# A change to a kernel

A Trainium2 kernel in raw Bass. Each change is traced through the code before it is run; then its result is given, and at the end why.

## The kernel

This version passes the check below. Parts that the changes do not touch are left out, as marked.

~~~python
import concourse.bass as bass
from concourse import mybir
F32 = mybir.dt.float32
F32R = mybir.dt.float32r
BF16 = mybir.dt.bfloat16
I32 = mybir.dt.int32
U32 = mybir.dt.uint32
ALU = mybir.AluOpType
ACT = mybir.ActivationFunctionType
AX = mybir.AxisListType.X
P = 128
NG = 64
GG = 4
N = NG // GG
GW = GG * P
E0 = 6
# ... lines 17 to 22 left out
MASKED = -5.0e9
LIFT = 2.0 ** 120
# ... lines 25 to 35 stand in the diff
        eng.wait_ge(sem, value)
def settle(eng, sem, value=1):
    eng.wait_ge(sem, value)
def cols(g):
    return bass.ds(g * GW, GW)
# ... lines 41 to 44 left out
def norm_stage(nc, name):
# ... lines 46 to 54 left out
    st["shift"] = nc.alloc_sbuf_tensor(name + "_shift", [P, GG], F32)
# ... lines 56 to 63 left out
        last = v.bn_stats(st["stats"][:, t, :], src(t))
# ... lines 65 to 69 left out
        last = v.bn_aggr(st["mv"][:, t, :], st["stats"][:, t, :])
    last.then_inc(st["var_ready"], 1)
def norm_root(st, p, eps, minus_half, g, rstd_used):
    p.wait_ge(st["var_ready"], g + 1)
    p.tensor_tensor(st["vare"][:, :], st["mv"][:, :, 1], eps[:, :], ALU.add).then_inc(st["vare_ready"], 1)
    p.wait_ge(st["vare_ready"], g + 1)
    need(p, rstd_used, g)
    p.tensor_tensor(st["rstd"][:, :], st["vare"][:, :], minus_half[:, :], ALU.pow).then_inc(st["rstd_ready"], 1)
# ... lines 78 to 86 left out
        last = a.activation(dst(t), src(t), ACT.Identity, bias=st["shift"][:, t:t + 1],
                            scale=st["rstd"][:, t:t + 1])
    last.then_inc(st["xn_ready"], 1)
def norm_apply(st, v, dst, src, g):
    v.wait_ge(st["rstd_ready"], g + 1)
    for t in range(GG):
        last = v.tensor_scalar(dst(t), src(t), st["mv"][:, t, 0:1], st["rstd"][:, t:t + 1],
                               ALU.subtract, ALU.mult)
    last.then_inc(st["xn_ready"], 1)
# ... lines 96 to 105 left out
    def sb(what, cols=GW, dt=F32):
        return nc.alloc_sbuf_tensor(name + "_" + what, [P, cols], dt)
    def sem(what):
        return nc.alloc_semaphore(name + "_" + what)
# ... lines 110 to 131 left out
    st["wh_ready"] = sem("wh_ready")
    st["split_step"] = sem("split_step")
# ... lines 134 to 144 left out
    st["y_ready"] = sem("y_ready")
# ... lines 146 to 148 left out
    st["x_ready"] = sem("x_ready")
# ... lines 150 to 154 left out
def attn_pe_transpose_x(st, pe, ident, src, g, source_ready, value):
    pe.wait_ge(source_ready, value)
    need(pe, st["y_ready"], g)
    for t in range(GG):
        last = pe.transpose(st["bank"][:, t * P:(t + 1) * P], src[:, t * P:(t + 1) * P], ident[:, :])
    last.then_inc(st["xT_done"], 1)
def attn_pe_project(st, pe, g):
    pe.wait_ge(st["xT_ready"], g + 1)
    for t in range(GG):
        last = pe.matmul(st["part"](t)[:, 0:WIDE], st["xT"][:, t * P:(t + 1) * P], st["wc"][:, :],
                         start=True, stop=True, skip_group_check=True)
    last.then_inc(st["wh_done"], 1)
# ... lines 167 to 175 left out
        last = pe.matmul(st["bank"][:, t * P:(t + 1) * P], spread[:, 1, t, :], st["rows"][:, :], start=False,
                         stop=True, skip_group_check=True)
    last.then_inc(st["z_done"], 1)
def attn_pe_transpose_probs(st, pe, ident, g):
    pe.wait_ge(st["pr_ready"], g + 1)
    for t in range(GG):
        last = pe.transpose(st["bank"][:, t * P:(t + 1) * P], st["pr"][:, t * P:(t + 1) * P], ident[:, :])
    last.then_inc(st["prT_done"], 1)
# ... lines 184 to 187 left out
        last = pe.matmul(st["part"](t)[:, 0:P + 1], st["prT"][:, s], st["wh"][:, t, 0:P + 1],
                         start=True, stop=True, skip_group_check=True)
    last.then_inc(st["agg_done"], 1)
def attn_act_xT(st, a, g):
    a.wait_ge(st["xT_done"], g + 1)
    need(a, st["wh_done"], g)
    a.activation(st["xT"][:, :], st["bank"][:, :], ACT.Copy).then_inc(st["xT_ready"], 1)
# ... lines 195 to 198 left out
def attn_act_z(st, a, g):
    a.wait_ge(st["z_done"], g + 1)
    need(a, st["elu_ready"], g)
    a.activation(st["lk"][:, :], st["bank"][:, :], ACT.Copy).then_inc(st["z_ready"], 1)
# ... lines 203 to 208 left out
        last = a.activation(st["pr"][:, s], st["lk"][:, s], ACT.Exp, bias=st["nm"][:, t:t + 1])
    last.then_inc(st["pr_ready"], 1)
def attn_act_prT(st, a, g):
    a.wait_ge(st["prT_done"], g + 1)
    need(a, st["x_ready"], g)
    a.activation(st["prT"][:, :], st["bank"][:, :], ACT.Copy).then_inc(st["prT_ready"], 1)
def attn_act_elu(st, a, g):
    a.wait_ge(st["y_ready"], g + 1)
    a.activation(st["lk"][:, :], st["y"][:, :], ACT.Exp).then_inc(st["yexp_ready"], 1)
    a.wait_ge(st["yexp_ready"], g + 1)
    a.activation(st["lk"][:, :], st["lk"][:, :], ACT.Relu, bias=1.0, scale=-1.0).then_inc(st["yneg_ready"], 1)
# ... lines 220 to 234 left out
def attn_dve_y(st, v, g):
    v.wait_ge(st["agg_done"], g + 1)
    v.reciprocal(st["rsum"][:, :], st["parts"][:, :, 0]).then_inc(st["rsum_ready"], 1)
    v.wait_ge(st["rsum_ready"], g + 1)
    v.tensor_tensor(tiles(st["y"][:, :]), st["parts"][:, :, 1:P + 1], per_tile(st["rsum"][:, :]), ALU.mult)\
        .then_inc(st["y_ready"], 1)
def attn_dve_elu(st, v, g):
    v.wait_ge(st["yneg_ready"], g + 1)
    v.scalar_tensor_tensor(st["prT"][:, :], st["lk"][:, :], -1.0, st["y"][:, :], ALU.mult, ALU.max)\
        .then_inc(st["elu_ready"], 1)
# ... lines 245 to 247 left out
    p.tensor_tensor(part_of(st, 0), scores_of(st), zero[:, :, :], ALU.add).then_inc(st["split_step"], 1)
# ... lines 249 to 254 left out
def attn_pool_residual(st, p, x, src, const_ready, g):
    settle(p, const_ready)
    p.wait_ge(st["elu_ready"], g + 1)
    p.tensor_tensor(x[:, cols(g)], src, st["prT"][:, :], ALU.add).then_inc(st["x_ready"], 1)
def build(nc, A, out):
    def sb(name, shape, dt=F32):
        return nc.alloc_sbuf_tensor(name, shape, dt)
    def sem(name):
        return nc.alloc_semaphore(name)
# ... lines 264 to 270 stand in the diff
    x = sb("x", [P, NG * P])
    shift3 = sb("shift3", [P, NG])
    rstd3 = sb("rstd3", [P, NG])
    xnT3 = sb("xnT3", [P, NG * P])
    xin = sb("xin", [P, 2, GW])
    xe = sb("xe", [P, 2, GW])
    mask = sb("mask", [P, NG * P], BF16)
    adj_in = sb("adj_in", [P, 2, GW], I32)
    ident = sb("ident", [P, P])
    identb = sb("identb", [P, P], BF16)
    ones = sb("ones", [P, P])
    minus_half = sb("minus_half", [P, GG])
# ... lines 283 to 289 stand in the diff
    at0 = attn_stage(nc, "at0", b_at0, at0_parts)
    at1 = attn_stage(nc, "at1", b_at1, at1_parts)
    rn = norm_stage(nc, "route")
    pn = norm_stage(nc, "pool")
    r_xn = sb("r_xn", [P, GW])
    p_xn = sb("p_xn", [P, GW])
# ... lines 296 to 300 left out
    rh = sb("rh", [RH + 1, GW])
# ... lines 302 to 316 stand in the diff
    lg = sb("lg", [P, GG, E0])
    lgmx = sb("lgmx", [P, GG])
    lgd = sb("lgd", [P, GG, E0])
    pe0 = sb("pe0", [P, GG, E0])
# ... lines 321 to 326 left out
    pd = sb("pd", [P, GG, E0])
    pq = sb("pq", [P, GG, E0])
# ... lines 329 to 338 stand in the diff
    br = sb("br", [NG, E1])
# ... lines 340 to 352 left out
    b1row = sb("b1row", [P, E1, FC * P], BF16)
# ... lines 354 to 359 stand in the diff
    down_bank = [[bank[2], bank[3]], [bank[6], bank[7]]]
    res = [at0["xT"], at0["prT"]]
    xb = [at1["xT"], at0["y"]]
    sm = [at1["y"], at1["lk"]]
    fin = [at1["pr"], at1["prT"]]
    x_loaded = sem("x_loaded")
    xin_loaded = sem("xin_loaded")
    adj_loaded = sem("adj_loaded")
    small_loaded = sem("small_loaded")
    early_loaded = sem("early_loaded")
    late_loaded = sem("late_loaded")
    const_step = sem("const_step")
# ... lines 372 to 375 left out
    wc_done = sem("wc_done")
# ... lines 377 to 382 stand in the diff
    r_xnT_done = sem("r_xnT_done")
# ... lines 384 to 388 left out
    lg_ready = sem("lg_ready")
# ... lines 390 to 403 stand in the diff
    xnT3_ready = sem("xnT3_ready")
# ... lines 405 to 422 left out
    scaled_ready = sem("scaled_ready")
# ... lines 424 to 430 stand in the diff
            body(i, i)
        with eng.Fori(3, N - 4, 2) as i:
            body(i, 3)
# ... lines 434 to 440 left out
    def live(stage, i0, shift=0):
        return 0 <= i0 + LEAD[stage] + shift < N
    def newest(i, i0, stage):
        lead = LEAD[stage] + 1
        if isinstance(i, int):
            return max(0, min(i + lead, N))
        return i + lead
    with nc.Block() as block:
        @block.sync
        def _(sp):
# ... lines 451 to 462 left out
            def load(g, par):
# ... lines 464 to 473 left out
                need(sp, adj_loaded, 16 * g)
                need(sp, mask_ready, g - 1)
                sp.dma_start(tiles(adj_in[:, par, :]), ag[g] if isinstance(g, int) else
# ... lines 477 to 488 stand in the diff
            sp.wait_ge(brow_zero, 3)
            cut = E1 * FC * P
            sp.dma_start(b1row[0:3, :, :].rearrange("q e f -> q (e f)"), br_dram[:, 0:cut]).then_inc(brow_loaded, 16)
            sp.dma_start(b2row[0:3, :, :].rearrange("q e f -> q (e f)"), br_dram[:, cut:]).then_inc(brow_loaded, 16)
# ... lines 493 to 503 left out
            with sp.Fori(2, N - 1, 2) as g:
                load_w1(g, 0)
# ... lines 506 to 511 stand in the diff
            p.wait_ge(const_step, 3)
            for m in (ident, identb):
                p.affine_select(out=m[:, :], in_=m[:, :], compare_op=ALU.not_equal, fill=1.0, base=0,
                                pattern=[[-1, P]], channel_multiplier=1).then_inc(const_ready, 1)
            p.affine_select(out=centre[:, :], in_=centre[:, :], compare_op=ALU.not_equal, fill=1.0 - 1.0 / P, base=0,
                            pattern=[[-1, P]], channel_multiplier=1).then_inc(const_ready, 1)
# ... lines 518 to 527 left out
            for q in range(3):
                p.wait_ge(spread_step, 3 + q)
                p.affine_select(out=spread[:, :, :, :].rearrange("p w t d -> p (w t) d"),
                                in_=spread[:, :, :, :].rearrange("p w t d -> p (w t) d"),
                                compare_op=ALU.not_equal, fill=1.0, base=-q,
# ... lines 533 to 570 stand in the diff
                    g = i - 2
                    norm_root(pn, p, eps, minus_half, g, pn["xn_ready"])
                    norm_shift(pn, p, minus_one, g)
                    p.tensor_copy(rstd3[:, bass.ds(g * GG, GG)], pn["rstd"][:, :])
                    p.wait_ge(pn["shift_step"], 2 * g + 2)
                    p.tensor_copy(shift3[:, bass.ds(g * GG, GG)], pn["shift"][:, :])
# ... lines 577 to 582 stand in the diff
            p.wait_ge(late_loaded, LATE)
# ... lines 584 to 606 left out
        def _(a):
            with nc.allow_non_contiguous_dma(reason="bias columns, once"):
# ... lines 609 to 611 left out
                a.dma_start(h1[:, :, :].rearrange("p a f -> p (a f)")[:, 0:E0 * P],
                            A["L0_ffn_expert_w1"].rearrange("e d h -> d e h")).then_inc(early_loaded, 16)
                a.dma_start(h2[:, 0, 0:RH], A["L0_ffn_router_w1"]).then_inc(early_loaded, 16)
                a.dma_start(rb1[:, :], A["L0_ffn_router_b1"].unsqueeze(1)).then_inc(small_loaded, 16)
                a.dma_start(rw2[0:RH, :], A["L0_ffn_router_w2"]).then_inc(small_loaded, 16)
# ... lines 617 to 628 stand in the diff
                a.activation(h2[:, e % 2, :], b_h2[:, :], ACT.Relu, bias=b2[:, e:e + 1]).then_inc(h2_ready, 1)
            def relu1(n, e):
                a.wait_ge(l1_done, n + 1)
                a.activation(h1[:, e % 2, :], b_h1[:, :], ACT.Relu, bias=b1[:, e:e + 1]).then_inc(h1_ready, 1)
            def x_tile(g):
                return lambda t: x[:, bass.ds(g * GW + t * P, P)]
            def buf_tile(buf):
                return lambda t: buf[:, t * P:(t + 1) * P]
            def pooled(g):
# ... lines 638 to 644 stand in the diff
                run = live("experts", i0)
                if i0 == -LEAD["route"]:
                    a.wait_ge(small_loaded, SMALL)
                    a.wait_ge(split_step, 4)
                attn0, attn1, route, pool = (live(k, i0) for k in ("attn0", "attn1", "route", "pool"))
# ... lines 650 to 721 stand in the diff
                a.activation(dst, src, ACT.Exp).then_inc(head_act, 1)
# ... lines 723 to 759 left out
        def _(v):
# ... lines 761 to 769 left out
            def split_w1():
# ... lines 771 to 773 left out
                v.tensor_copy(rw1h[:, :], h2[:, 0, 0:RH]).then_inc(split_step, 1)
                v.wait_ge(split_step, 2)
                v.tensor_tensor(w1l[:, :], raw, w1h[:, :].bitcast(F32), ALU.subtract).then_inc(split_step, 1)
                v.tensor_tensor(rw1l[:, :], h2[:, 0, 0:RH], rw1h[:, :].bitcast(F32), ALU.subtract)\
# ... lines 778 to 800 stand in the diff
            def buf_tile(buf):
                return lambda t: buf[:, t * P:(t + 1) * P]
            def make_mask(g, par):
# ... lines 804 to 814 stand in the diff
                v.tensor_copy(lg[:, :, :], b_misc[:, 0:GG * E0].rearrange("p (t e) -> p t e", t=GG))\
                    .then_inc(lg_ready, 1)
                v.wait_ge(lg_ready, g + 1)
# ... lines 818 to 847 left out
            def route_weights(g):
# ... lines 849 to 851 left out
                v.scalar_tensor_tensor(pqs[:, :, :].rearrange("p t e -> p (t e)"), rank[:, :], 2.0,
                                       pq[:, :, :].rearrange("p t e -> p (t e)"), ALU.is_lt, ALU.mult)\
                    .then_inc(route_step, 1)
                v.wait_ge(route_step, base + 11)
                v.tensor_reduce(qsum[:, :], pqs[:, :, :], AX, ALU.add).then_inc(route_step, 1)
# ... lines 857 to 876 stand in the diff
                v.wait_ge(br_step, 1)
                v.tensor_tensor(brrest[:, :], brsrc[:, :], brpart[:, 0, :], ALU.subtract).then_inc(br_step, 1)
# ... lines 879 to 882 left out
            def measure(st, g, source_ready, value, src=None):
                settle(v, const_ready)
                v.wait_ge(source_ready, value)
                need(v, st["var_ready"], g)
                norm_measure(st, v, src or x_tile(g), g, st["xn_ready"] if st in (rn, pn) else st["rstd_ready"])
            def body(i, i0):
# ... lines 889 to 960 stand in the diff
            count = [0]
# ... lines 962 to 1039 left out
        def _(pe):
# ... lines 1041 to 1053 left out
            def layer1(n, g, par, e):
# ... lines 1055 to 1057 left out
                pe.matmul(b_h1[:, :], w1h[:, ws], xnTl[:, par, :], start=False, stop=True)\
                    .then_inc(l1_done, 1)
            def layer2(n, e):
# ... lines 1061 to 1075 stand in the diff
                    s = slice(t * P, (t + 1) * P)
# ... lines 1077 to 1091 stand in the diff
                last.then_inc(r_xnT_done, 1)
            def route_hidden(g, par):
# ... lines 1094 to 1099 left out
            def route_logits(g):
                pe.wait_ge(rh_ready, g + 1)
                for t in range(GG):
                    last = pe.matmul(b_misc[:, t * E0:(t + 1) * E0], rh[:, t * P:(t + 1) * P], rw2[:, :],
                                     start=True, stop=True)
                last.then_inc(lg_done, 1)
# ... lines 1106 to 1117 stand in the diff
                attn0, attn1, route, pool = (live(k, i0) for k in ("attn0", "attn1", "route", "pool"))
                par = i0 % 2
                n = i * E0
                if i0 == -LEAD["attn0"]:
                    pe.wait_ge(spread_step, 6)
                    pe.wait_ge(ones_ready, 2)
# ... lines 1124 to 1199 stand in the diff
                    pe.wait_ge(xnTl_ready, i + 2)
# ... lines 1201 to 1211 stand in the diff
            pe.wait_ge(late_loaded, LATE)
            pe.wait_ge(xnT3_ready, N)
            pe.matmul(b_misc[0:NG, 0:E1], msum[:, :], wr[:, :], start=True, stop=True).then_inc(head_pe, 1)
# ... lines 1215 to 1290 left out
~~~

## The check

Each version is built for the chip and then run in the instruction-level simulator with its race detector on. The run must end, and the outputs must be finite and agree with the reference within bounds. A version can fail by a data race, a semaphore race, a deadlock, NaN or inf, wrong values, a read of memory that it has not written, or a refusal by the build. The simulator fills memory that was never written with NaN and refuses most reads of bytes that still belong to an earlier tile. The race detector takes semaphore waits and drains, with what follows from them, as order. Queue order serves between TensorE's matmuls and transposes, except in the row-tile case below; on another engine it does not order a compute instruction's write after an earlier compute instruction's read, whatever the distance. It also counts as data races, when nothing orders them, two engines on one PSUM bank and 32-partition quadrant, reads included; two matmuls from different row tiles of one tiling mode into one bank and quadrant; and two Pool instructions in which different Q7 cores both read or both write the same 16 partitions, the cores being counted from each operand's start partition. A wait on an engine's compute instruction covers its earlier compute instructions. Most reads of SBUF or PSUM bytes last written under another tensor's name are refused, padding included.

## Change 1, to the kernel above

~~~diff
--- before.py
+++ after.py
@@ -25,11 +25,12 @@
 JUST_BELOW = -1e-30
 CAPACITY = float(-(-NG * P * 5 // (4 * E1)))
 SLOTS = 6
-ROUTE = 18
+ROUTE = 14
 SLOT = 2 * GG
 STRIDE = 172
 WIDE = P + 2
-KW = 9 * E0
+KW = GG * E0
+KB = 64 + KW
 LEAD = {"norm0": 3, "attn0": 2, "route": 1, "experts": 0, "attn1": -1, "pool": -2}
 def need(eng, sem, value):
     if not isinstance(value, int) or value > 0:
@@ -264,7 +265,7 @@
     bank = [nc.alloc_psum_tensor("bank%d" % b, [P, GW], F32)[:, :] for b in range(4)]
     wide = nc.alloc_psum_tensor("wide", [P, 4 * GW], F32)
     bank += [wide[:, b * GW:(b + 1) * GW] for b in range(4)]
-    b_h2, b_h1, b_out, b_wts, b_at0, b_parts, b_at1, b_misc = bank
+    b_h2, b_h1, b_out, b_pool, b_at0, b_parts, b_at1, b_misc = bank
     at0_parts = wide[:, 0:GG * STRIDE]
     at1_parts = wide[:, 2 * GW - P - 40:2 * GW - P - 40 + GG * STRIDE]
     const_ready = sem("const_ready")
@@ -283,7 +284,6 @@
     minus_one = sb("minus_one", [P, GG])
     eps = sb("eps", [P, GG])
     level = sb("level", [P, E0, E0])
-    pick = sb("pick", [KW, E0, P], BF16)
     centre = sb("centre", [P, P])
     spread = sb("spread", [P, 2, GG, P], BF16)
     zero = sb("zero", [P, GG, 2])
@@ -302,15 +302,19 @@
     rw2 = sb("rw2", [RH + 1, E0])
     w1h = sb("w1h", [P, E0 * P], F32R)
     w1l = sb("w1l", [P, E0 * P], F32R)
-    rowpart = sb("rowpart", [KW, 3])
+    tilemark = sb("tilemark", [P, GG, P // GG], BF16)
+    rowtile = sb("rowtile", [P, GG])
     w2 = sb("w2", [P, E0, P])
     w3 = sb("w3", [P, E0, P])
     b1 = sb("b1", [P, E0])
     b2 = sb("b2", [P, E0])
-    b3 = sb("b3", [KW, P])
-    b3r = sb("b3r", [KW, 2, P])
-    b3a = sb("b3a", [KW, 3, P], BF16)
-    b3p = sb("b3p", [KW, P], BF16)
+    b3 = sb("b3", [KB, P])
+    b3h = sb("b3h", [KB, P], F32R)
+    b3l = sb("b3l", [KB, P])
+    b3x = sb("b3x", [KB, GG, P], F32R)
+    wrow = sb("wrow", [KW, P])
+    wrows = sb("wrows", [KB, P], F32R)
+    wide_w = sb("wide_w", [P, E0, GW])
     h1 = sb("h1", [P, 2, GW])
     h2 = sb("h2", [P, 2, GW])
     h2w = sb("h2w", [P, 2, GW])
@@ -329,10 +333,7 @@
     pqs = sb("pqs", [P, GG, E0])
     qsum = sb("qsum", [P, GG])
     qrc = sb("qrc", [P, GG])
-    wgt = sb("wgt", [P, GG, E0])
-    wr1 = sb("wr1", [P, GG, E0])
-    wparts = sb("wparts", [P, GG, 3, 3, E0], BF16)
-    wpT = sb("wpT", [KW, 2, GW], BF16)
+    wgt = sb("wgt", [P, E0, GG])
     W2 = sb("W2", [P, E1, FF])
     msum = sb("msum", [P, NG])
     wr = sb("wr", [P, E1])
@@ -354,6 +355,7 @@
     b2row = sb("b2row", [P, E1, P], BF16)
     onesb = sb("onesb", [P, P], BF16)
     w1c = mask[:, :].bitcast(F32).rearrange("p (s k f) -> p s k f", s=SLOT, k=2)
+    w_dram = nc.dram_tensor("w_scratch", (2, E0, GW), F32).ap()
     br_dram = nc.dram_tensor("br_scratch", (3, (E1 * FC + E1) * P), BF16).ap()
     hid = [at0["lk"], at0["pr"], p_xn, w2[:, 0:GG, :].rearrange("p a d -> p (a d)")]
     up_bank = [bank[0], bank[1], bank[4], bank[5]]
@@ -377,6 +379,7 @@
     wc_ready = sem("wc_ready")
     spread_step = sem("spread_step")
     level_ready = sem("level_ready")
+    b3_zero = sem("b3_zero")
     ones_ready = sem("ones_ready")
     split_step = sem("split_step")
     mask_ready = sem("mask_ready")
@@ -390,14 +393,17 @@
     route_step = sem("route_step")
     pe0_ready = sem("pe0_ready")
     pq_ready = sem("pq_ready")
-    wpT_done = sem("wpT_done")
-    wpT_ready = sem("wpT_ready")
+    wrow_done = sem("wrow_done")
+    wrow_ready = sem("wrow_ready")
+    wrow_high = sem("wrow_high")
+    wrow_low = sem("wrow_low")
+    w_stored = sem("w_stored")
+    w_loaded = [sem("w_loaded%d" % e) for e in range(E0)]
     l1_done = sem("l1_done")
     l2_done = sem("l2_done")
     l3_done = sem("l3_done")
     h1_ready = sem("h1_ready")
     h2_ready = sem("h2_ready")
-    wb_done = sem("wb_done")
     h2w_ready = sem("h2w_ready")
     x_experts_ready = sem("x_experts_ready")
     p_xnT_done = sem("p_xnT_done")
@@ -424,7 +430,7 @@
     fin_ready = sem("fin_ready")
     stored = [sem("stored%d" % q) for q in range(2)]
     EARLY = 16 * 6
-    SMALL = 16 * 16
+    SMALL = 16 * 19
     LATE = 16 * 8
     def rounds(eng, body):
         for i in range(-3, 3):
@@ -477,12 +483,28 @@
                              ag[bass.ds(g, 1)].rearrange("a p t d -> p (a t) d")).then_inc(adj_loaded, 16)
             sp.dma_start(at0["w"][:, 0:P], A["L0_gnn_W"]).then_inc(early_loaded, 16)
             sp.dma_start(at1["w"][:, 0:P], A["L1_gnn_W"]).then_inc(early_loaded, 16)
+            def weights(g, par):
+                settle(sp, const_ready)
+                need(sp, h2w_ready, (g - 1) * E0 + 1)
+                settle(sp, const_ready)
+                sp.wait_ge(wrow_ready, g + 1)
+                sp.dma_start(w_dram[par].rearrange("e (t p) -> (e t) p", p=P), wrow[:, :]).then_inc(w_stored, 16)
+                settle(sp, const_ready)
+                sp.wait_ge(w_stored, 16 * g + 16)
+                for e in range(E0):
+                    if e > 0:
+                        settle(sp, const_ready)
+                        need(sp, h2w_ready, (g - 1) * E0 + e + 1)
+                    sp.dma_start(wide_w[:, e, :], w_dram[par, e].partition_broadcast(P)).then_inc(w_loaded[e], 16)
             load(0, 0)
             load(1, 1)
             load_late()
-            with sp.Fori(2, N - 1, 2) as g:
-                load(g, 0)
-                load(g + 1, 1)
+            def body(i, i0):
+                if i0 >= 2 - LEAD["norm0"] and live("norm0", i0):
+                    load(i + 3, (i0 + 1) % 2)
+                if live("route", i0):
+                    weights(i + 1, (i0 + 1) % 2)
+            rounds(sp, body)
             sp.wait_ge(br_step, 4)
             sp.dma_start(br_dram.rearrange("q (a p) -> a q p", p=P), brpart[:, :, :]).then_inc(br_stored, 16)
             sp.wait_ge(br_stored, 16)
@@ -506,6 +528,7 @@
                 load_w1(g + 1, 1)
         @block.gpsimd
         def _(p):
+            p.memset(b3[:, :], 0.0).then_inc(b3_zero, 1)
             p.memset(ident[:, :], 0.0).then_inc(const_step, 1)
             p.memset(identb[:, :], 0.0).then_inc(const_step, 1)
             p.memset(centre[:, :], -1.0 / P).then_inc(const_step, 1)
@@ -533,38 +556,26 @@
                                 pattern=[[-16, 2 * GG], [0, P]], channel_multiplier=1).then_inc(spread_step, 1)
             def later_constants():
                 p.memset(level[:, :, :], JUST_BELOW).then_inc(const_step, 1)
-                p.memset(pick[:, :, :], 0.0).then_inc(const_step, 1)
-                p.memset(rowpart[:, :], 1.0).then_inc(const_step, 1)
+                p.memset(tilemark[:, :, :], 0.0).then_inc(const_step, 1)
+                p.memset(wrows[:, :].bitcast(F32), 0.0).then_inc(const_step, 1)
                 p.wait_ge(const_step, 6)
                 p.affine_select(out=level[:, :, :], in_=level[:, :, :], compare_op=ALU.is_gt, fill=0.0, base=0,
                                 pattern=[[1, E0], [-1, E0]], channel_multiplier=0).then_inc(level_ready, 1)
-                p.affine_select(out=rowpart[:, :], in_=rowpart[:, :], compare_op=ALU.is_ge, fill=0.0, base=0,
-                                pattern=[[-3 * E0, 3]], channel_multiplier=1).then_inc(const_step, 1)
-                p.wait_ge(const_step, 7)
-                p.affine_select(out=rowpart[:, :], in_=rowpart[:, :], compare_op=ALU.is_ge, fill=0.0,
-                                base=3 * E0 - 1, pattern=[[3 * E0, 3]], channel_multiplier=-1)\
+                p.affine_select(out=tilemark[:, :, :], in_=tilemark[:, :, :], compare_op=ALU.not_equal, fill=1.0,
+                                base=0, pattern=[[-1, GG], [-GG, P // GG]], channel_multiplier=1)\
                     .then_inc(const_step, 1)
-                for q in range(3):
-                    p.wait_ge(const_step, 8 + q)
-                    p.affine_select(out=pick[:, :, :], in_=pick[:, :, :], compare_op=ALU.not_equal, fill=1.0,
-                                    base=-q * E0, pattern=[[-1, E0], [0, P]], channel_multiplier=1)\
-                        .then_inc(const_step, 1)
                 p.memset(onesb[:, :], 1.0).then_inc(brow_zero, 1)
                 p.memset(b1row[:, :, :], 0.0).then_inc(brow_zero, 1)
                 p.memset(b2row[:, :, :], 0.0).then_inc(brow_zero, 1)
             def body(i, i0):
-                if live("attn0", i0, -1):
-                    attn_pool_residual(at0, p, x, x[:, cols(i + 1)], const_ready, i + 1)
+                if live("attn0", i0):
+                    attn_pool_split(at0, p, zero, i + 2)
                 if live("route", i0):
                     norm_root(rn, p, eps, minus_half, i + 1, rn["xn_ready"])
-                if live("attn0", i0):
-                    attn_pool_split(at0, p, zero, i + 2)
                 if live("attn1", i0):
                     norm_root(at1["norm"], p, eps, minus_half, i - 1, at1["wh_ready"])
                 if live("attn1", i0, -1):
                     attn_pool_residual(at1, p, x, xe[:, i0 % 2, :], const_ready, i - 2)
-                if live("norm0", i0):
-                    norm_root(at0["norm"], p, eps, minus_half, i + 3, at0["wh_ready"])
                 if live("attn1", i0):
                     attn_pool_split(at1, p, zero, i - 1)
                 if live("pool", i0):
@@ -577,6 +588,10 @@
                     settle(p, const_ready)
                     need(p, p_xnT_done, g)
                     norm_apply_pool(pn, p, p_xn[:, :], x[:, cols(g)], const_ready, g)
+                if live("norm0", i0):
+                    norm_root(at0["norm"], p, eps, minus_half, i + 3, at0["wh_ready"])
+                if live("attn0", i0):
+                    attn_pool_residual(at0, p, x, x[:, cols(i + 2)], const_ready, i + 2)
                 if i0 == -LEAD["attn0"]:
                     later_constants()
             rounds(p, body)
@@ -617,12 +632,14 @@
                 a.dma_start(rw2[RH:RH + 1, :], A["L0_ffn_router_b2"].unsqueeze(0)).then_inc(small_loaded, 16)
                 a.dma_start(b1[:, :], A["L0_ffn_expert_b1"].rearrange("e p -> p e")).then_inc(small_loaded, 16)
                 a.dma_start(b2[:, :], A["L0_ffn_expert_b2"].rearrange("e p -> p e")).then_inc(small_loaded, 16)
-                for q in range(9):
-                    a.dma_start(b3[q * E0:(q + 1) * E0, :], A["L0_ffn_expert_b3"]).then_inc(small_loaded, 16)
                 a.dma_start(w2[:, :, :], A["L0_ffn_expert_w2"].rearrange("e d h -> d e h"))\
                     .then_inc(small_loaded, 16)
                 a.dma_start(w3[:, :, :], A["L0_ffn_expert_w3"].rearrange("e d h -> d e h"))\
                     .then_inc(small_loaded, 16)
+                a.wait_ge(b3_zero, 1)
+                for q in range(3):
+                    for t in range(GG):
+                        a.dma_start(b3[32 * q + t:32 * q + KW:GG, :], A["L0_ffn_expert_b3"]).then_inc(small_loaded, 16)
             def relu2(n, e):
                 a.wait_ge(l2_done, n + 1)
                 need(a, h2w_ready, n - 1)
@@ -638,7 +655,7 @@
                 a.wait_ge(p_xnT_done, g + 1)
                 for t in range(GG):
                     m = bass.ds(g * GG + t, 1)
-                    last = a.activation(xnT3[:, bass.ds(g * GW + t * P, P)], b_misc[:, t * P:(t + 1) * P],
+                    last = a.activation(xnT3[:, bass.ds(g * GW + t * P, P)], b_pool[:, t * P:(t + 1) * P],
                                         ACT.Copy, accum_out=msum[:, m])
                 last.then_inc(xnT3_ready, 1)
             def body(i, i0):
@@ -650,72 +667,74 @@
                 n = i * E0
                 if live("attn1", i0, -1):
                     attn_act_prT(at1, a, i - 2)
-                if attn0:
-                    attn_act_xT(at0, a, i + 2)
                 if run:
                     relu2(n, 0)
-                if live("pool", i0, -1):
-                    pooled(i - 3)
-                if run:
                     relu1(n + 1, 1)
-                if run:
-                    relu2(n + 1, 1)
-                if live("attn1", i0, -1):
-                    attn_act_elu(at1, a, i - 2)
-                if run:
-                    relu1(n + 2, 2)
                 if attn0:
                     attn_act_rows(at0, a, i + 2)
-                if attn1:
-                    attn_act_xT(at1, a, i - 1)
-                if run:
-                    relu2(n + 2, 2)
-                if attn0:
-                    attn_act_z(at0, a, i + 2)
-                if run:
-                    relu1(n + 3, 3)
                 if route:
                     g = i + 1
                     a.wait_ge(r_xnT_done, g + 1)
                     need(a, l1_done, (g - 1) * E0)
                     a.activation(xnTh[:, (i0 + 1) % 2, :], b_misc[:, :], ACT.Copy).then_inc(xnTh_ready, 1)
                 if run:
-                    relu2(n + 3, 3)
+                    relu2(n + 1, 1)
+                if live("attn1", i0, -1):
+                    attn_act_elu(at1, a, i - 2)
                 if attn0:
-                    attn_act_exp(at0, a, i + 2)
-                if run:
-                    relu1(n + 4, 4)
+                    attn_act_z(at0, a, i + 2)
+                if run:
+                    relu1(n + 2, 2)
+                if attn1:
+                    attn_act_xT(at1, a, i - 1)
+                if run:
+                    relu2(n + 2, 2)
                 if route:
                     g = i + 1
                     a.wait_ge(rh_done, g + 1)
                     need(a, lg_done, g)
                     a.activation(rh[0:RH, :], b_misc[0:RH, :], ACT.Relu, bias=rb1[:, :]).then_inc(rh_ready, 1)
+                if run:
+                    relu1(n + 3, 3)
+                if attn0:
+                    attn_act_exp(at0, a, i + 2)
+                if run:
+                    relu2(n + 3, 3)
+                if attn0:
+                    attn_act_prT(at0, a, i + 2)
+                if run:
+                    relu1(n + 4, 4)
+                if route:
+                    a.wait_ge(route_step, ROUTE * (i + 1) + 2)
+                    a.activation(pe0[:, :, :], lgd[:, :, :], ACT.Exp).then_inc(pe0_ready, 1)
                 if attn1:
                     attn_act_rows(at1, a, i - 1)
-                if attn0:
-                    attn_act_prT(at0, a, i + 2)
                 if run:
                     relu2(n + 4, 4)
+                    relu1(n + 5, 5)
                 if attn1:
                     attn_act_z(at1, a, i - 1)
-                if run:
-                    relu1(n + 5, 5)
-                if route:
-                    a.wait_ge(route_step, ROUTE * (i + 1) + 2)
-                    a.activation(pe0[:, :, :], lgd[:, :, :], ACT.Exp).then_inc(pe0_ready, 1)
+                if route:
+                    a.wait_ge(route_step, ROUTE * (i + 1) + 7)
+                    a.activation(pq[:, :, :], pd[:, :, :], ACT.Exp).then_inc(pq_ready, 1)
+                if attn0:
+                    attn_act_elu(at0, a, i + 2)
+                if pool:
+                    pooled(i - 2)
+                if live("attn0", i0, 1):
+                    attn_act_xT(at0, a, i + 3)
                 if run:
                     relu2(n + 5, 5)
+                if live("experts", i0, 1):
+                    relu1(n + 6, 0)
                 if attn1:
                     attn_act_exp(at1, a, i - 1)
                 if route:
-                    a.wait_ge(route_step, ROUTE * (i + 1) + 7)
-                    a.activation(pq[:, :, :], pd[:, :, :], ACT.Exp).then_inc(pq_ready, 1)
-                if live("experts", i0, 1):
-                    relu1(n + 6, 0)
-                if attn0:
-                    attn_act_elu(at0, a, i + 2)
+                    g = i + 1
+                    a.wait_ge(wrow_ready, g + 1)
+                    a.activation(wrows[0:KW, :], wrow[:, :], ACT.Copy).then_inc(wrow_high, 1)
+                    a.activation(wrows[64:KB, :], wrow[:, :], ACT.Copy).then_inc(wrow_high, 1)
             rounds(a, body)
-            pooled(N - 1)
             for at, dst, src in ((3, hd[:, 3, :], hd[:, 1, :]), (12, hd[:, 8, :], hd[:, 7, :]),
                                  (19, hd[:, 11, 0:2], hd[:, 10, 0:2])):
                 a.wait_ge(head_dve, at)
@@ -778,23 +797,17 @@
                     .then_inc(split_step, 1)
             def split_b3():
                 v.wait_ge(small_loaded, SMALL)
-                v.wait_ge(const_step, 8)
+                v.wait_ge(const_step, 7)
                 v.wait_ge(level_ready, 1)
-                v.tensor_copy(b3a[:, 0, :], b3[:, :]).then_inc(split_step, 1)
-                v.wait_ge(split_step, 5)
-                v.tensor_tensor(b3r[:, 0, :], b3[:, :], b3a[:, 0, :], ALU.subtract).then_inc(split_step, 1)
+                v.tensor_reduce(rowtile[:, :], tilemark[:, :, :], AX, ALU.max).then_inc(split_step, 1)
+                v.tensor_copy(b3h[:, :], b3[:, :]).then_inc(split_step, 1)
                 v.wait_ge(split_step, 6)
-                v.tensor_copy(b3a[:, 1, :], b3r[:, 0, :]).then_inc(split_step, 1)
+                v.tensor_tensor(b3l[:, :], b3[:, :], b3h[:, :].bitcast(F32), ALU.subtract).then_inc(split_step, 1)
                 v.wait_ge(split_step, 7)
-                v.tensor_tensor(b3a[:, 2, :], b3r[:, 0, :], b3a[:, 1, :], ALU.subtract).then_inc(split_step, 1)
-                v.wait_ge(split_step, 8)
-                v.tensor_scalar(b3r[:, 0, :], b3a[:, 0, :], rowpart[:, 0:1], None, ALU.mult).then_inc(split_step, 1)
-                v.wait_ge(split_step, 9)
-                v.scalar_tensor_tensor(b3r[:, 1, :], b3a[:, 1, :], rowpart[:, 1:2], b3r[:, 0, :], ALU.mult, ALU.add)\
-                    .then_inc(split_step, 1)
-                v.wait_ge(split_step, 10)
-                v.scalar_tensor_tensor(b3p[:, :], b3a[:, 2, :], rowpart[:, 2:3], b3r[:, 1, :], ALU.mult, ALU.add)\
-                    .then_inc(split_step, 1)
+                for t in range(GG):
+                    v.tensor_scalar(b3x[0:64, t, :], b3h[0:64, :].bitcast(F32), rowtile[0:64, t:t + 1], None, ALU.mult)
+                    v.tensor_scalar(b3x[64:KB, t, :], b3l[64:KB, :], rowtile[64:KB, t:t + 1], None, ALU.mult)\
+                        .then_inc(split_step, 1)
                 v.memset(rh[RH:RH + 1, :], 1.0).then_inc(split_step, 1)
             def x_tile(g):
                 return lambda t: x[:, bass.ds(g * GW + t * P, P)]
@@ -804,11 +817,11 @@
                 v.wait_ge(adj_loaded, 16 * g + 16)
                 v.tensor_scalar(mask[:, cols(g)], adj_in[:, par, :], 0.0, MASKED, ALU.is_le, ALU.mult)\
                     .then_inc(mask_ready, 1)
-            def weigh(n, e):
+            def weigh(n, g, e):
                 v.wait_ge(h2_ready, n + 1)
-                v.wait_ge(wb_done, n + 1)
+                v.wait_ge(w_loaded[e], 16 * g + 16)
                 need(v, l3_done, n - 1)
-                v.tensor_tensor(h2w[:, e % 2, :], h2[:, e % 2, :], b_wts[:, :], ALU.mult).then_inc(h2w_ready, 1)
+                v.tensor_tensor(h2w[:, e % 2, :], h2[:, e % 2, :], wide_w[:, e, :], ALU.mult).then_inc(h2w_ready, 1)
             def route_first(g):
                 base = ROUTE * g
                 v.wait_ge(lg_done, g + 1)
@@ -857,20 +870,19 @@
                 v.wait_ge(route_step, base + 12)
                 v.reciprocal(qrc[:, :], qsum[:, :]).then_inc(route_step, 1)
                 v.wait_ge(route_step, base + 13)
-                v.tensor_tensor(wgt[:, :, :], pqs[:, :, :], qrc[:, :].unsqueeze(2).broadcast_to([P, GG, E0]),
-                                ALU.mult).then_inc(route_step, 1)
-                v.wait_ge(route_step, base + 14)
-                need(v, wpT_done, g)
-                v.tensor_copy(wparts[:, :, :, 0, :], wgt[:, :, :].unsqueeze(2).broadcast_to([P, GG, 3, E0])).then_inc(route_step, 1)
-                v.wait_ge(route_step, base + 15)
-                v.tensor_tensor(wr1[:, :, :], wgt[:, :, :], wparts[:, :, 0, 0, :], ALU.subtract)\
-                    .then_inc(route_step, 1)
-                v.wait_ge(route_step, base + 16)
-                v.tensor_copy(wparts[:, :, :, 1, :], wr1[:, :, :].unsqueeze(2).broadcast_to([P, GG, 3, E0])).then_inc(route_step, 1)
-                v.wait_ge(route_step, base + 17)
-                v.tensor_tensor(wparts[:, :, :, 2, :], wr1[:, :, :].unsqueeze(2).broadcast_to([P, GG, 3, E0]),
-                                wparts[:, :, :, 1, :], ALU.subtract)\
-                    .then_inc(route_step, 1)
+                need(v, wrow_done, g)
+                v.tensor_tensor(wgt[:, :, :].rearrange("p e t -> p t e"), pqs[:, :, :],
+                                qrc[:, :].unsqueeze(2).broadcast_to([P, GG, E0]), ALU.mult).then_inc(route_step, 1)
+            def weight_rows(g):
+                v.wait_ge(wrow_done, g + 1)
+                need(v, w_stored, 16 * g)
+                need(v, wrow_high, 2 * g)
+                need(v, wrow_low, g)
+                v.tensor_copy(wrow[:, :], b_misc[0:KW, 0:P]).then_inc(wrow_ready, 1)
+            def weight_low(g):
+                v.wait_ge(wrow_high, 2 * g + 2)
+                v.tensor_tensor(wrows[32:32 + KW, :], wrow[:, :], wrows[0:KW, :].bitcast(F32), ALU.subtract)\
+                    .then_inc(wrow_low, 1)
             def split_br():
                 v.wait_ge(late_loaded, LATE)
                 v.tensor_copy(brpart[:, 0, :], brsrc[:, :]).then_inc(br_step, 1)
@@ -889,72 +901,71 @@
                 run = live("experts", i0)
                 n = i * E0
                 attn0, attn1, route, pool = (live(k, i0) for k in ("attn0", "attn1", "route", "pool"))
-                if live("attn0", i0, -1):
-                    attn_dve_elu(at0, v, i + 1)
+                if live("route", i0, -1):
+                    weight_low(i)
+                if attn0:
+                    attn_dve_wh(at0, v, i + 2)
+                if route:
+                    measure(rn, i + 1, at0["x_ready"], i + 2)
                 if live("attn1", i0, -1):
                     attn_dve_y(at1, v, i - 2)
                 if route:
-                    measure(rn, i + 1, at0["x_ready"], i + 2)
+                    need(v, r_xnT_done, i + 1)
+                    norm_apply(rn, v, buf_tile(r_xn), x_tile(i + 1), i + 1)
                 if live("experts", i0, -1):
                     v.wait_ge(l3_done, i * E0)
                     need(v, at1["x_ready"], i - 2)
                     v.tensor_tensor(xe[:, (i0 + 1) % 2, :], b_out[:, :], x[:, cols(i - 1)], ALU.add)\
                         .then_inc(x_experts_ready, 1)
-                if run:
-                    v.wait_ge(wpT_done, i + 1)
-                    need(v, wb_done, (i - 1) * E0)
-                    v.tensor_copy(wpT[:, i0 % 2, :], b_misc[0:KW, 0:GW // 2].bitcast(BF16)).then_inc(wpT_ready, 1)
-                if attn0:
-                    attn_dve_wh(at0, v, i + 2)
                 if attn1:
                     measure(at1["norm"], i - 1, x_experts_ready, i, lambda t: xe[:, (i0 + 1) % 2, t * P:(t + 1) * P])
                 if run:
-                    weigh(n, 0)
-                if route:
-                    need(v, r_xnT_done, i + 1)
-                    norm_apply(rn, v, buf_tile(r_xn), x_tile(i + 1), i + 1)
-                if live("attn1", i0, -1):
-                    attn_dve_elu(at1, v, i - 2)
-                if live("norm0", i0):
-                    measure(at0["norm"], i + 3, x_loaded, 16 * (i + 3) + 16)
-                if run:
-                    weigh(n + 1, 1)
-                if attn0:
-                    attn_dve_max(at0, v, i + 2)
+                    weigh(n, i, 0)
                 if route:
                     g = i + 1
                     par = (i0 + 1) % 2
                     v.wait_ge(xnTh_ready, g + 1)
                     v.tensor_tensor(xnTl[:, par, :], b_misc[:, :], xnTh[:, par, :].bitcast(F32),
                                     ALU.subtract).then_inc(xnTl_ready, 1)
+                if live("attn1", i0, -1):
+                    attn_dve_elu(at1, v, i - 2)
+                if attn0:
+                    attn_dve_max(at0, v, i + 2)
+                if run:
+                    weigh(n + 1, i, 1)
+                if i0 == -LEAD["norm0"]:
+                    split_w1()
                 if attn1:
                     attn_dve_wh(at1, v, i - 1)
-                if run:
-                    weigh(n + 2, 2)
+                if live("norm0", i0):
+                    measure(at0["norm"], i + 3, x_loaded, 16 * (i + 3) + 16)
+                    make_mask(i + 3, (i0 + 1) % 2)
                 if pool:
                     measure(pn, i - 2, at1["x_ready"], i - 1)
-                if live("norm0", i0):
-                    make_mask(i + 3, (i0 + 1) % 2)
-                if i0 == -LEAD["norm0"]:
-                    split_w1()
-                if run:
-                    weigh(n + 3, 3)
+                if run:
+                    weigh(n + 2, i, 2)
                 if route:
                     route_first(i + 1)
+                if attn0:
+                    attn_dve_y(at0, v, i + 2)
+                if route:
+                    route_rank(i + 1)
+                if run:
+                    weigh(n + 3, i, 3)
                 if attn1:
                     attn_dve_max(at1, v, i - 1)
-                if run:
-                    weigh(n + 4, 4)
-                if route:
-                    route_rank(i + 1)
+                if route:
+                    route_weights(i + 1)
                 if attn0:
-                    attn_dve_y(at0, v, i + 2)
+                    attn_dve_elu(at0, v, i + 2)
                 if i0 == -LEAD["attn0"]:
                     split_b3()
                 if run:
-                    weigh(n + 5, 5)
-                if route:
-                    route_weights(i + 1)
+                    weigh(n + 4, i, 4)
+                if route:
+                    weight_rows(i + 1)
+                if run:
+                    weigh(n + 5, i, 5)
                 if i0 == 2:
                     split_br()
             rounds(v, body)
@@ -1061,15 +1072,12 @@
                 pe.wait_ge(h1_ready, n + 1)
                 need(pe, h2_ready, n)
                 pe.matmul(b_h2[:, :], w2[:, e, :], h1[:, e % 2, :], start=True, stop=True).then_inc(l2_done, 1)
-            def spread_weights(n, par, e):
-                need(pe, h2w_ready, n)
-                pe.matmul(b_wts[:, :], pick[:, e, :], wpT[:, par, :], start=True, stop=True).then_inc(wb_done, 1)
-            def bias3(g, par):
+            def bias3(g):
+                pe.wait_ge(wrow_high, 2 * g + 2)
+                pe.wait_ge(wrow_low, g + 1)
                 need(pe, x_experts_ready, g)
-                for t in range(GG):
-                    s = slice(t * P, (t + 1) * P)
-                    pe.matmul(b_out[:, s], wpT[:, par, s], b3p[:, :], start=(t == 0), stop=False,
-                              skip_group_check=True)
+                pe.matmul(b_out[:, :], wrows[:, :], b3x[:, :, :].rearrange("p t d -> p (t d)"), start=True, stop=False,
+                          skip_group_check=True)
             def layer3(n, e):
                 pe.wait_ge(h2w_ready, n + 1)
                 for t in range(GG):
@@ -1077,15 +1085,13 @@
                     last = pe.matmul(b_out[:, s], h2w[:, e % 2, s], w3[:, e, :], start=False,
                                      stop=(e == E0 - 1), skip_group_check=True)
                 last.then_inc(l3_done, 1)
-            def weights_transpose(i):
-                for t in range(GG):
-                    last = pe.transpose(b_misc[:, :].bitcast(BF16)[0:KW, t * P:(t + 1) * P],
-                                        wparts[:, t, :, :, :].rearrange("p a b e -> p (a b e)"), identb[:, :])
-                last.then_inc(wpT_done, 1)
+            def weights_transpose(g):
+                pe.wait_ge(route_step, ROUTE * (g + 1))
+                pe.transpose(b_misc[0:KW, 0:P], wgt[:, :, :].rearrange("p e t -> p (e t)"), ident[:, :])\
+                    .then_inc(wrow_done, 1)
             def route_transpose(i, i0):
                 pe.wait_ge(rn["xn_ready"], i + 2)
-                need(pe, wpT_ready, newest(i, i0, "experts"))
-                need(pe, xnT3_ready, newest(i - 1, i0 - 1, "pool"))
+                need(pe, wrow_ready, i + 1)
                 for t in range(GG):
                     q = slice(t * P, (t + 1) * P)
                     last = pe.transpose(b_misc[:, q], r_xn[:, q], ident[:, :])
@@ -1106,12 +1112,10 @@
             def pool_transpose(i, i0):
                 g = i - 2
                 pe.wait_ge(pn["xn_ready"], g + 1)
-                need(pe, lg_ready, newest(i, i0, "route"))
-                need(pe, wpT_ready, newest(i, i0, "experts"))
                 need(pe, xnT3_ready, g)
                 for t in range(GG):
                     q = slice(t * P, (t + 1) * P)
-                    last = pe.transpose(b_misc[:, q], p_xn[:, q], ident[:, :])
+                    last = pe.transpose(b_pool[:, q], p_xn[:, q], ident[:, :])
                 last.then_inc(p_xnT_done, 1)
             def body(i, i0):
                 run = live("experts", i0)
@@ -1124,76 +1128,69 @@
                 if i0 == -LEAD["route"]:
                     pe.wait_ge(small_loaded, SMALL)
                     pe.wait_ge(split_step, 12)
-                    pe.wait_ge(const_step, 11)
+                    pe.wait_ge(const_step, 7)
                 if run:
                     layer2(n, 0)
                 if live("attn1", i0, -1):
-                    need(pe, at0["y_ready"], newest(i - 1, i0 - 1, "attn0"))
+                    need(pe, at0["wh_ready"], newest(i, i0, "attn0"))
                     attn_pe_aggregate(at1, pe, i - 2)
                 if live("experts", i0, -1):
                     layer3(n - 1, E0 - 1)
                 if run:
-                    pe.wait_ge(route_step, ROUTE * (i + 1))
-                    need(pe, xnT3_ready, newest(i - 1, i0 - 1, "pool"))
                     layer1(n + 1, i, par, 1)
-                    weights_transpose(i)
-                if attn0:
-                    need(pe, at1["y_ready"], newest(i - 1, i0 - 1, "attn1"))
-                    attn_pe_project(at0, pe, i + 2)
-                if run:
-                    layer2(n + 1, 1)
-                    layer1(n + 2, i, par, 2)
-                    pe.wait_ge(wpT_ready, i + 1)
-                    spread_weights(n, par, 0)
-                    bias3(i, par)
                 if attn0:
                     attn_pe_rows(at0, pe, identb, i + 2)
-                if attn1:
-                    attn_pe_transpose_x(at1, pe, ident, xe[:, (i0 + 1) % 2, :], i - 1, x_experts_ready, i)
-                if run:
-                    layer3(n, 0)
-                    spread_weights(n + 1, par, 1)
-                if run:
-                    layer2(n + 2, 2)
+                if route:
+                    route_transpose(i, i0)
+                if run:
+                    layer2(n + 1, 1)
                 if attn0:
                     pe.wait_ge(mask_ready, i + 3)
                     attn_pe_scores(at0, pe, identb, mask, spread, i + 2)
                 if run:
+                    layer1(n + 2, i, par, 2)
+                    bias3(i)
+                if attn1:
+                    attn_pe_transpose_x(at1, pe, ident, xe[:, (i0 + 1) % 2, :], i - 1, x_experts_ready, i)
+                if run:
+                    layer3(n, 0)
+                if route:
+                    route_hidden(i + 1, 1 - par)
+                if run:
+                    layer2(n + 2, 2)
                     layer1(n + 3, i, par, 3)
-                if route:
-                    route_transpose(i, i0)
+                if attn1:
+                    need(pe, at1["y_ready"], newest(i - 1, i0 - 1, "attn1"))
+                    attn_pe_project(at1, pe, i - 1)
                 if run:
                     layer3(n + 1, 1)
-                    spread_weights(n + 2, par, 2)
-                if attn1:
-                    need(pe, at0["wh_ready"], newest(i, i0, "attn0"))
-                    attn_pe_project(at1, pe, i - 1)
+                if route:
+                    route_logits(i + 1)
+                if attn0:
+                    attn_pe_transpose_probs(at0, pe, ident, i + 2)
                 if run:
                     layer2(n + 3, 3)
                     layer1(n + 4, i, par, 4)
-                if route:
-                    route_hidden(i + 1, 1 - par)
                 if attn1:
                     attn_pe_rows(at1, pe, identb, i - 1)
                 if run:
                     layer3(n + 2, 2)
-                    spread_weights(n + 3, par, 3)
-                if attn0:
-                    attn_pe_transpose_probs(at0, pe, ident, i + 2)
-                if run:
-                    layer2(n + 4, 4)
-                if attn1:
-                    attn_pe_scores(at1, pe, identb, mask, spread, i - 1)
-                if run:
-                    layer1(n + 5, i, par, 5)
-                if route:
-                    route_logits(i + 1)
-                if run:
-                    layer3(n + 3, 3)
-                    spread_weights(n + 4, par, 4)
                 if attn0:
                     need(pe, at1["wh_ready"], newest(i, i0, "attn1"))
                     attn_pe_aggregate(at0, pe, i + 2)
+                if run:
+                    layer2(n + 4, 4)
+                    layer1(n + 5, i, par, 5)
+                if attn1:
+                    attn_pe_scores(at1, pe, identb, mask, spread, i - 1)
+                if run:
+                    layer3(n + 3, 3)
+                if pool:
+                    pool_transpose(i, i0)
+                if live("attn0", i0, 1):
+                    attn_pe_transpose_x(at0, pe, ident, xin[:, (i0 + 1) % 2, :], i + 3, xin_loaded, 16 * (i + 3) + 16)
+                if route:
+                    weights_transpose(i + 1)
                 if run:
                     layer2(n + 5, 5)
                 if live("experts", i0, 1):
@@ -1201,11 +1198,9 @@
                     layer1(n + 6, i + 1, 1 - par, 0)
                 if run:
                     layer3(n + 4, 4)
-                    spread_weights(n + 5, par, 5)
-                if pool:
-                    pool_transpose(i, i0)
                 if live("attn0", i0, 1):
-                    attn_pe_transpose_x(at0, pe, ident, xin[:, (i0 + 1) % 2, :], i + 3, xin_loaded, 16 * (i + 3) + 16)
+                    need(pe, at0["y_ready"], newest(i, i0, "attn0"))
+                    attn_pe_project(at0, pe, i + 3)
                 if attn1:
                     attn_pe_transpose_probs(at1, pe, ident, i - 1)
             rounds(pe, body)
~~~

### Trace

1. Hunks in order.
- `ROUTE` 18→14, `KW` = 24, `KB` = 88; `b_wts` (bank 3) becomes `b_pool`.
- `pick`, `rowpart`, `b3r`/`b3a`/`b3p`, `wr1`, `wparts`, `wpT` go. `tilemark`, `rowtile`, `b3h`/`b3l`/`b3x`, `wrow`, `wrows`, `wide_w`, `w_dram` arrive.
- Semaphores `b3_zero`, `wrow_*`, `w_stored`, `w_loaded[e]` arrive; `SMALL` is 19*16.
- SP runs `load` and new `weights` in rounds.
- Pool: `b3` memset, new constants, new order.
- ACT: 12 `b3` DMAs, `pooled` one round earlier from bank 3, new order, `wrows` copies.
- DVE: `split_b3`, `weigh`, `weight_rows`, `weight_low`, new order.
- PE: f32r `bias3`, fp32 `weights_transpose`, at0 projection moved to the end of the previous round.

2. Constants. `const_step`: 3 early memsets, 3 later ones = 6, one `affine_select` = 7; DVE and PE wait 7. `split_step`: 4, then reduce 5, copy 6, subtract 7, four tiles 11, `rh` memset 12; PE waits 12. `small_loaded`: 16-9+12 = 19. `route_step`: the wait for base+13 is followed by one increment, giving 14. All agree.

3. Bias layout. `b3[32*q+t : 32*q+24 : 4]` fills rows t, t+4, ..., t+20, six rows, so row 4e+t of each block holds expert e. `tilemark` is 1 where p = t+4j, hence `rowtile[p,t]` = (p%4==t). `wgt` as "(e t)" transposes to row 4e+t as well. `wrows` holds high at 0..23, low at 32..55, high at 64..87, against b3h, b3h, b3l. Rows 24..31 and 56..63 are zero from the memset. The three products are the intended ones.

4. Are the zeros in place? ACT waits `b3_zero` before the 12 DMAs, which are disjoint. The `wrows` memset is counted in `const_step` 7; DVE waits that in `split_b3`, before any `wrow_ready`, and ACT writes `wrows` only after `wrow_ready`. Ordered.

5. Operands. `weight_low` reads two SBUF inputs at partition 0 and writes at 32; ACT writes at 64. The Trainium skill's VectorE page warns of two inputs in different quadrants; these share one. `bias3` is K=88, 512 columns, one bank. GpSimd touches no PSUM. The fp32 zeroing of an f32r tensor through `bitcast(F32)` is zero in either form; the Trainium skill does not say that it is refused.

6. DRAM path. Group g stores after `wrow_ready` g+1, waits `w_stored` 16g+16, then loads each expert. For g=0 the `need` values are non-positive. For g=2 the store to slot 0 needs `h2w_ready` 7; weigh(6) follows weigh(5) of g=0, each having waited its `w_loaded[e]` for its group, so the old loads have landed. Expert 3 of g=2 needs `h2w_ready` 10, i.e. weigh(9) has read `wide_w[:,3]` and waited 32 on `w_loaded[3]`. One DMA is in flight per semaphore, which meets the skill's DMA rule about shared semaphores.

7. `wrow` and `wrows` reuse. `weight_rows(g)` needs `w_stored` 16g, `wrow_high` 2g, `wrow_low` g: all three readers. ACT overwrites `wrows` for i+1 after `wrow_ready` i+2, which follows `wrow_done` of a transpose issued after `bias3(i)`; PE completion order from the skill's TensorE page covers the matmul read.

8. `b_misc`. Route transpose of i+1 needs `wrow_ready` i+1, the read for group i. Logits follow `rh_ready`. The weights transpose waits route_step 14(i+2), later on DVE than the `lg` copy. `bank[3]` has only `pool_transpose` and `pooled`, guarded by `xnT3_ready` g. The last `pooled` is i=17, group 15, so the removed tail call is replaced.

9. Shared parts bank. at0 parts occupy columns 0..645, at1 parts 856..1501, each partly in `b_parts`. PE order in round i: at1 aggregate(i-2) needs at0 wh i+3; at1 project(i-1) needs at1 y i-1; at0 aggregate(i+2) needs at1 wh i; at0 project(i+3) needs at0 y i+3. Each names the reader of the preceding write. At i=-3 the values clamp to 0; at i=14 the first clamps to 16, which wh of group 15 has reached. The at0 x transpose needs `y_ready` i+3, clearing its own bank.

10. Does the earlier at0 projection at i=-3 read `wc` too soon? The printed PE body has no `wc_ready` wait, and the old i=-2 projection had none in the body either. The prelude lines are left out; only PE reads `wc`, so nothing printed shows a lost wait.

11. Deadlock, middle round i=5. DVE wh(at0,7) uses the rstd of Pool round 4. Pool split(7) and rn root follow; DVE y(at1,3) needs PE aggregate, which needs wh count 8. norm_apply lets PE transpose; the expert sum gives `x_experts_ready` 5 for bias3(5). weigh(30) uses load 5, issued by SP in round 4 after weight_rows(5). ACT xnTh, then DVE xnTl, then PE hidden. ACT z(7) precedes relu1(32), but PE scores precede layer2(32). DVE y(at0,7) needs aggregate, whose at1 wh comes earlier on DVE. ACT pe0 needs step +2 from route_first; scores(at1) follow ACT rows. pq precedes route_weights; PE's x transpose and weights_transpose follow; weight_rows precedes weigh(35), whose relu2 does not need it. SP finishes at `h2w_ready` 30 for g=6 loads, expert 5 needing weigh(35), then issues load(9). No cycle.

12. Startup: DVE split_b3 waits for Pool's later constants, after residual(at0,0), which needs DVE elu, earlier on DVE. SP load(2) at i=-1 uses slot 0; the final load 15 is at i=12. The tail weight_low runs i=0..15.

13. at0 buffers: ACT prT(7) needs `x_ready` 7 from residual(6) of the previous round; ACT z needs `elu_ready`; ACT xT(8) needs `wh_done` 8. Residual writes x after that group's statistics.

14. Space: added 16656 B, removed 6172 B, net about +10.2 KiB per partition. E1 and the stage sizes are left out, so the total cannot be formed; this stays a residual risk.

15. Weighing: no fault appears on the printed lines. The riskiest new access is the reload of `wide_w[:, e, :]` under the running weighs, closed by `need(sp, h2w_ready, (g - 1) * E0 + e + 1)`. The forecast is a pass, with hidden space and prelude lines as the doubt.

Verdict before the run: it passes the check (chance of passing: 76 in 100).

### Result

The version passed the check. It also gave the right result on a Trainium2 chip.

## Why change 1 passed

A near version read memory that it had not written, or went out of bounds:

~~~text
RuntimeError: Attempt to read data for sbuf tensor b3 (id: 99) accessed memory that's partially uninitialized
~~~

From that version to this one:

~~~diff
--- before.py
+++ after.py
@@ -380,4 +380,5 @@
     spread_step = sem("spread_step")
     level_ready = sem("level_ready")
+    b3_zero = sem("b3_zero")
     ones_ready = sem("ones_ready")
     split_step = sem("split_step")
@@ -484,11 +485,15 @@
             sp.dma_start(at1["w"][:, 0:P], A["L1_gnn_W"]).then_inc(early_loaded, 16)
             def weights(g, par):
+                settle(sp, const_ready)
+                need(sp, h2w_ready, (g - 1) * E0 + 1)
+                settle(sp, const_ready)
                 sp.wait_ge(wrow_ready, g + 1)
-                for e in range(E0):
-                    need(sp, w_loaded[e], 16 * g)
                 sp.dma_start(w_dram[par].rearrange("e (t p) -> (e t) p", p=P), wrow[:, :]).then_inc(w_stored, 16)
+                settle(sp, const_ready)
                 sp.wait_ge(w_stored, 16 * g + 16)
                 for e in range(E0):
-                    need(sp, h2w_ready, (g - 1) * E0 + e + 1)
+                    if e > 0:
+                        settle(sp, const_ready)
+                        need(sp, h2w_ready, (g - 1) * E0 + e + 1)
                     sp.dma_start(wide_w[:, e, :], w_dram[par, e].partition_broadcast(P)).then_inc(w_loaded[e], 16)
             load(0, 0)
@@ -524,4 +529,5 @@
         @block.gpsimd
         def _(p):
+            p.memset(b3[:, :], 0.0).then_inc(b3_zero, 1)
             p.memset(ident[:, :], 0.0).then_inc(const_step, 1)
             p.memset(identb[:, :], 0.0).then_inc(const_step, 1)
@@ -627,11 +633,12 @@
                 a.dma_start(b1[:, :], A["L0_ffn_expert_b1"].rearrange("e p -> p e")).then_inc(small_loaded, 16)
                 a.dma_start(b2[:, :], A["L0_ffn_expert_b2"].rearrange("e p -> p e")).then_inc(small_loaded, 16)
-                for q in range(3):
-                    for t in range(GG):
-                        a.dma_start(b3[32 * q + t:32 * q + KW:GG, :], A["L0_ffn_expert_b3"]).then_inc(small_loaded, 16)
                 a.dma_start(w2[:, :, :], A["L0_ffn_expert_w2"].rearrange("e d h -> d e h"))\
                     .then_inc(small_loaded, 16)
                 a.dma_start(w3[:, :, :], A["L0_ffn_expert_w3"].rearrange("e d h -> d e h"))\
                     .then_inc(small_loaded, 16)
+                a.wait_ge(b3_zero, 1)
+                for q in range(3):
+                    for t in range(GG):
+                        a.dma_start(b3[32 * q + t:32 * q + KW:GG, :], A["L0_ffn_expert_b3"]).then_inc(small_loaded, 16)
             def relu2(n, e):
                 a.wait_ge(l2_done, n + 1)
~~~

The easiest place to break is the padding of `b3`. It has `KB` = 88 rows. The twelve DMAs fill 0..23, 32..55 and 64..87, so no DMA writes 24..31 or 56..63. Yet `v.tensor_copy(b3h[:, :], b3[:, :])` reads all 88, and so does the subtraction into `b3l`.

`p.memset(b3[:, :], 0.0).then_inc(b3_zero, 1)` writes the 16 gap rows. `a.wait_ge(b3_zero, 1)` puts the DMAs after it, so the zeros cannot land on loaded biases. DVE's wait on `small_loaded` for `SMALL`, 16 * 19, then covers both, since the twelve DMAs are among the nineteen counted.

The near version had the same strided loads but neither the memset nor the wait. Its message names `b3` as "partially uninitialized", which fits those gap rows. The reading instruction is not named; the copy into `b3h` is likely, being the first printed read. The rule, that a version can fail by a read of bytes never written, comes from the check and the message. The zero rows in `wrows` would not excuse that read: it comes earlier, and by arithmetic zero times a NaN left there is still NaN (not run on a chip).

The near version's other difference, the SP waits in `weights`, does not touch `b3`.

The trace in hindsight. The forecast was right. Steps 3 and 4 decided it: the block layout, then the `b3` memset ordered before the twelve DMAs. Step 4 did not name the 16 gap rows of `b3` or the full-height copy that reads them.

Step 8 is false in "`bank[3]` has only `pool_transpose` and `pooled`": `down_bank` also names `bank[3]`, and the code that uses it is left out. Step 11 is false in "SP finishes at `h2w_ready` 30 for g=6 loads": the waits run from 31, that is (6 - 1) * 6 + 1, to 36 for expert 5.

Step 10 rested on the left-out prelude and step 14 on unprinted sizes. The result settles that the build found space and that the simulator saw no race over `wc` or in the head.

To carry over. When a packed operand gets blocks aligned to 32 partitions, compare the rows its loads write with the rows its first full-height read takes, and check that a fill of the gaps is ordered before the loads.
